# Multi-layer graph attention with edge features and per-destination softmax

A Trainium2 kernel in raw Bass, and a series of changes to it. Each change is traced through the code, then its result is given.

Each of L layers walks the edges as T columns of 128, in groups of four columns, blocks of 16 and super-blocks of 48. GpSimd gathers source-node features by indirect DMA into a ring of three `rows` buffers, the Scalar and Vector engines add the edge and destination columns, and TensorE transposes each group and multiplies it into edge features and attention scores. The Scalar and Vector engines turn the scores into exponential weights and scan the weighted rows along runs of edges with one destination; GpSimd then gathers each node's last entry from `u_tab` into `z`, from which the next node features are computed. The engine queues are ordered by semaphores: `src_rows` and `prod_done` guard the ring, `first_out`, `u_fixed` and `z_in` guard the tables, and `pace()` bounds the indirect DMAs by the counter `written`.

## The inputs

The reference program's inputs, by name, type and shape:

~~~text
x: float32 [3125, 32]
src: int32 [103125]
dst: int32 [103125]
edge_attr_32: float32 [103125, 32]
L0_gnn_W_ni: float32 [3, 32, 128]
L0_gnn_W_nj: float32 [3, 32, 128]
L0_gnn_W_fij: float32 [3, 32, 128]
L0_gnn_W_node: float32 [3, 32, 128]
L0_gnn_attn: float32 [3, 4, 32]
L0_gnn_bias: float32 [3, 128]
~~~

## The kernel

This version passes the check below. Parts that the changes do not touch are left out, as marked.

~~~python
from contextlib import ExitStack
import concourse.bass as bass
from concourse import mybir
F32 = mybir.dt.float32
I32 = mybir.dt.int32
ALU = mybir.AluOpType
ACT = mybir.ActivationFunctionType
AX = mybir.AxisListType
P = 128
GT = 4
SB = 16
SUBS = 3
SUP = SB * SUBS
RING = 3
QUEUED = 4
LEAD = 8
BIG = 1e38
FAR = float(1 << 20)
SLOPE = 0.2
def egat_kernel(nc, x, src, dst, edge_attr, W_ni, W_nj, W_fij, W_node, attn, bias, out):
    N, D = x.shape
    E = src.shape[0]
    L, H, _ = attn.shape
    HD = H * D
    C = D + 1
    K = C + 2 * D
    DST0, EF0 = C, C + D
    NG = -(-E // (P * GT))
    T = NG * GT
    NS = -(-T // SUP)
    NB = -(-T // SB)
    GB = SB // GT
    GS = SUP // GT
    FULL = E // T
    REST = E - FULL * T
    NQ = 125
    NCOL = N // NQ
    M = H + D
    W1 = SB + 1
    CH = C * H
    UR = CH + H
    HALF = [(0, D // 2), (D // 2, C)]
    assert NQ * NCOL == N and HD == P and FULL < P and E < P * T and NB == NS * SUBS
    def sup_w(s):
        return min(SUP, T - s * SUP)
    def sub_w(b):
        return min(SB, T - b * SB)
    def groups_to(q):
        l, s = divmod(q, NS)
        return l * NG + min((s + 1) * GS, NG)
    def scores_to(k):
        l, b = divmod(k, NB)
        return l * NG + min((b + 1) * GB, NG)
    nf_tab = nc.dram_tensor("nf_tab", (N, D), F32, kind="Internal").ap()
    ef_tab = nc.dram_tensor("ef_tab", (P * T, D), F32, kind="Internal").ap()
    edge_first = nc.dram_tensor("edge_first", (P * T, D), F32, kind="Internal").ap()
    u_tab = nc.dram_tensor("u_tab", (P * T, UR), F32, kind="Internal").ap()
    dst_tab = nc.dram_tensor("dst_tab", (P, T), F32, kind="Internal").ap()
    run_tab = nc.dram_tensor("run_tab", (N + 1, 1), F32, kind="Internal").ap()
    FULL16 = FULL // 16 * 16
    whole = [slice(a, b) for a, b in ((0, FULL16), (FULL16, FULL)) if b > a]
    NW = len(whole)
# ... lines 63 to 66 left out
    with ExitStack() as ctx:
        def sb(name, shape, dt=F32):
            return ctx.enter_context(nc.sbuf_tensor(name, shape, dt))
        def ps(name, shape):
            return ctx.enter_context(nc.psum_tensor(name, shape, F32))
        def sem(name):
            return ctx.enter_context(nc.semaphore(name))
        rows = [sb(f"rows{s}", [P, SUP * K]) for s in range(RING)]
        rows3 = [r[:, :].rearrange("p (t k) -> p t k", k=K) for r in rows]
        first_st = [sb(f"first_st{s}", [P, SUP * D]) for s in range(2)]
        first3 = [a[:, :].rearrange("p (t d) -> p t d", d=D) for a in first_st]
        ef_st = [sb(f"ef_st{s}", [P, SUP * D]) for s in range(2)]
        ef_st3 = [a[:, :].rearrange("p (t d) -> p t d", d=D) for a in ef_st]
        ef_new = sb("ef_new", [P, 2 * SUP * D])
        U = [sb(f"U{s}", [P, CH * W1]) for s in range(2)]
        mx = [sb(f"mx{s}", [P, H * W1]) for s in range(2)]
        mx3 = [a[:, :].rearrange("p (t h) -> p t h", h=H) for a in mx]
        up = [sb(f"up{s}", [P, SB * UR]) for s in range(2)]
        up3 = [a[:, :].rearrange("p (t c) -> p t c", c=UR) for a in up]
        sc = [sb(f"sc{s}", [P, H * SB]) for s in range(2)]
        sc3 = [a[:, :].rearrange("p (t h) -> p t h", h=H) for a in sc]
        e_dec = [sb(f"e_dec{s}", [P, H * W1]) for s in range(2)]
        ed3 = [a[:, :].rearrange("p (t h) -> p t h", h=H) for a in e_dec]
        e_wt = [sb(f"e_wt{s}", [P, H * SB]) for s in range(2)]
        xT = [sb(f"xT{s}", [P, GT * P]) for s in range(2)]
        f_low2 = sb("f_low", [P, 2 * GT * P])
        f_low = [f_low2[:, y * GT * P:(y + 1) * GT * P] for y in range(2)]
        lr2 = sb("lr", [P, 2 * GT * P])
        lr = [lr2[:, y * GT * P:(y + 1) * GT * P] for y in range(2)]
        src_sb = sb("src_sb", [P, T], I32)
        same = sb("same", [P, T])
        cut = sb("cut", [P, T])
        ident = sb("ident", [P, P])
        nf = sb("nf", [P, NCOL * D])
        nf3 = nf[0:NQ, :].rearrange("q (b d) -> q b d", d=D)
        x_sb = sb("x_sb", [NQ, NCOL * D])
        w_edge = [sb(f"w_edge{l}", [K, HD]) for l in range(L)]
        w_out = [sb(f"w_out{l}", [P, M]) for l in range(L)]
        w_node = [sb(f"w_node{l}", [P, D]) for l in range(L)]
        w_mean = sb("w_mean", [P, L * D])
        first_idx = sb("first_idx", [P, NCOL], I32)
        last_idx = sb("last_idx", [P, NCOL], I32)
        has_edge = sb("has_edge", [P, NCOL])
        d1_idx = sb("d1_idx", [P, 1], I32)
        joined = sb("joined", [P, P])
        apart = sb("apart", [P, P])
        end_get = sb("end_get", [P, 1], I32)
        end_put = sb("end_put", [P, 1], I32)
        nf_d1 = sb("nf_d1", [P, D])
        m_spread = sb("m_spread", [P, H * P])
        jw = sb("jw", [P, H * P])
        jwT = sb("jwT", [P, H * P])
        m_in = sb("m_in", [P, H])
        m_all = sb("m_all", [P, H])
        j_exp = sb("j_exp", [P, 2, H])
        j_wts = sb("j_wts", [P, 2, H])
        u_end = sb("u_end", [P, UR])
# ... lines 124 to 128 left out
        s4 = s_nd[0:NQ, :].rearrange("q (b d h) -> q b d h", h=H, d=D)
        xT_ps2 = ps("xT_ps", [P, 2 * GT * P])
        xT_ps = [xT_ps2[:, y * GT * P:(y + 1) * GT * P] for y in range(2)]
        f_ps = [ps(f"f_ps{s}", [P, GT * P]) for s in range(2)]
        o_ps = ps("o_ps", [P, GT * P])
        wide_ps = ps("wide_ps", [P, 2 * GT * P])
        dbc = [wide_ps[:, y * GT * P:(y + 1) * GT * P] for y in range(2)]
        wts = dbc[0][:, (C - D // 2) * W1:(C - D // 2) * W1 + H * SB]
        n_ps = wide_ps[0:NQ, 0:NCOL * D]
        runs_ps = ps("runs_ps", [P, GT * P])
        same_b = [runs_ps[:, s * SUP:(s + 1) * SUP] for s in range(2)]
        cut_b = [runs_ps[:, (2 + s) * SUP:(3 + s) * SUP] for s in range(2)]
        dcol = up[0][:, 0:T + 1].bitcast(I32)
        dcolf = up[1][:, 0:T + 1]
        xmp = jw[:, 0:P].bitcast(I32)
        first_f, next_f, node_f, part_f = (rden[:, a * NCOL:(a + 1) * NCOL] for a in range(4))
        mean = m_spread[0:NQ, 0:NCOL]
        var = m_spread[0:NQ, NCOL:2 * NCOL]
        xc = U[0][0:NQ, 0:NCOL * D].rearrange("q (b d) -> q b d", d=D)
        xsq = U[1][0:NQ, 0:NCOL * D].rearrange("q (b d) -> q b d", d=D)
        x3 = x_sb[:, :].rearrange("q (b d) -> q b d", d=D)
        below = z[:, 0:NCOL * P].rearrange("q (b p) -> q b p", p=P)
        pt = m_spread[:, 2 * NCOL:2 * NCOL + 8]
        slots = [a[:, c * T:(c + 1) * T] for a, n in
                 ((rows[1], SUP * K // T), (rows[2], SUP * K // T), (ef_new, 2 * SUP * D // T),
                  (U[0], CH * W1 // T), (U[1], CH * W1 // T), (z, NCOL * UR // T),
                  (s_nd, NCOL * HD // T), (f_low2, 1), (lr2, 1)) for c in range(n)]
        assert len(slots) >= NCOL
        zeroed = sem("zeroed")
        made = sem("made")
        dst_in = sem("dst_in")
        src_in = sem("src_in")
        x_in = sem("x_in")
        w_in = sem("w_in")
        w_made = sem("w_made")
        prep = sem("prep")
        lasts_t = sem("lasts_t")
        rooted = sem("rooted")
        dst_out = sem("dst_out")
        chunk_idx = sem("chunk_idx")
        chunk_in = [sem(f"chunk_in{w}") for w in range(5)]
        written = sem("written")
        counted = sem("counted")
        run_out = sem("run_out")
        run_in = sem("run_in")
        run_end_in = sem("run_end_in")
        normed = sem("normed")
        nf_ready = sem("nf_ready")
        tab_out = sem("tab_out")
        first_clear = sem("first_clear")
        first_out = sem("first_out")
        d1_in = sem("d1_in")
        src_rows = [[sem(f"src_rows{s}_{a}") for a in range(GS)] for s in range(RING)]
        ef_in = [sem(f"ef_in{s}") for s in range(2)]
        ef_clear = sem("ef_clear")
        ef_put = sem("ef_put")
        first_in = [sem(f"first_in{s}") for s in range(2)]
        sliced = sem("sliced")
        dst_spread = sem("dst_spread")
        turned = sem("turned")
        xT_ready = sem("xT_ready")
        f_ready = sem("f_ready")
        f_low_ready = sem("f_low_ready")
        lr_ready = sem("lr_ready")
        o_ready = sem("o_ready")
        sc_ready = sem("sc_ready")
        ef_ready = sem("ef_ready")
        ef_out = [sem(f"ef_out{s}") for s in range(2)]
        max_begun = sem("max_begun")
# ... lines 198 to 214 left out
        u_fixed = sem("u_fixed")
        z_in = [sem(f"z_in{a}") for a in range(3)]
        nd = sem("nd")
        s_turned = sem("s_turned")
        sT_ready = sem("sT_ready")
        n_ready = sem("n_ready")
        x_out = sem("x_out")
        groups = [range(g, min(g + GT, NCOL)) for g in range(0, NCOL, GT)]
        parts = [range(0, 2), range(2, 4), range(4, len(groups))]
        part_cols = [range(groups[p[0]][0], groups[p[-1]][-1] + 1) for p in parts]
        col_part = [a for a, cols in enumerate(part_cols) for _ in cols]
        NPART = len(parts)
        assert part_cols[2][0] * D == GT * P
        JS, NDS = 11, 3 * NPART
        WAVES = 5
        WCOLS = NCOL // WAVES
        DB = NQ
        DSTEP = -(-D // (GS - 3))
        WI = 16 * (5 + H)
        ENDJ = NG + 8
        REST_SUPS = -(-REST // SUP)
        def ef_loads(q):
            if q >= NS:
                return 1
            return NW + 1 if q < REST_SUPS else NW
        def ef_in_count(q):
            return 16 * sum(ef_loads(a) for a in range(q % 2, q + 1, 2))
        def visits(q, a):
            return sum((v % NS) * GS + a < NG for v in range(q % RING, q + 1, RING))
        def carry_of(u, w):
            return u[:, 0:CH * (w + 1)].rearrange("p (c t h) -> p c t h", t=w + 1, h=H)
        def ef_stores_to(q):
            return 16 * (q // 2 + 1)
        with nc.Block() as block:
            @block.sync
            def _(eng):
                def store_nf():
                    eng.dma_start(nf_tab.rearrange("(q b) c -> q (b c)", b=NCOL), nf[0:NQ, :]
                                  ).then_inc(tab_out, 16)
                def load_first(q):
                    s = q % NS
                    if q >= 2:
                        eng.wait_ge(dst_spread, (q - 1) * D)
                    eng.wait_ge(first_out, (q // NS + 1) * 16 * NCOL)
                    eng.dma_start(first_st[q % 2][:, 0:sup_w(s) * D],
                                  first_blk[:, s * SUP * D:(s * SUP + sup_w(s)) * D]
                                  ).then_inc(first_in[q % 2], 16)
                def load_ef(q):
                    l, s = divmod(q, NS)
                    w, to = sup_w(s), ef_st3[q % 2]
                    if q >= 2:
# ... lines 266 to 277 left out
                    else:
                        eng.wait_ge(ef_out[(q - NS) % 2], ef_stores_to(q - NS))
                        eng.dma_start(ef_st[q % 2][:, 0:w * D],
                                      ef_blk[:, s * SUP * D:(s * SUP + w) * D]
                                      ).then_inc(ef_in[q % 2], 16)
                def store_ef(q):
                    s = q % NS
                    w = sup_w(s)
                    eng.wait_ge(ef_ready, groups_to(q))
                    eng.dma_start(ef_blk[:, s * SUP * D:(s * SUP + w) * D],
                                  ef_new[:, (q % 2) * SUP * D:(q % 2 * SUP + w) * D]
                                  ).then_inc(ef_out[q % 2], 16)
                def store_u(k):
                    b = k % NB
                    eng.wait_ge(up_ready, 2 * k + 2)
                    w = sub_w(b)
                    eng.dma_start(u_blk[:, b * SB * UR:(b * SB + w) * UR], up[k % 2][:, 0:w * UR]
                                  ).then_inc(u_out[k % 2], 16)
# ... lines 296 to 307 left out
                for a in whole:
                    eng.dma_start(src_sb[a, :], src2[a, :]).then_inc(src_in, 16)
                eng.dma_start(src_sb[FULL:FULL + 1, 0:REST],
                              src[FULL * T:E].rearrange("(p t) -> p t", p=1)).then_inc(src_in, 16)
                eng.wait_ge(prep, 1)
# ... lines 313 to 339 left out
                for l in range(L):
                    q0, k0 = l * NS, l * NB
                    load_first(q0)
                    load_first(q0 + 1)
                    for s in range(NS):
                        if s and l < L - 1:
                            store_ef(q0 + s - 1)
                        if s + 2 < NS:
                            load_first(q0 + s + 2)
                            load_ef(q0 + s + 2)
                        for b in range(max(SUBS * s - 2, 0), SUBS * s + 1):
                            store_u(k0 + b)
                    if l < L - 1:
                        store_ef(q0 + NS - 1)
                    for b in range(SUBS * (NS - 1) + 1, NB):
                        store_u(k0 + b)
                    if l < L - 1:
                        load_ef(q0 + NS)
                        load_ef(q0 + NS + 1)
                        eng.wait_ge(nf_ready, (l + 2) * NPART)
                        store_nf()
                eng.wait_ge(nf_ready, (L + 1) * NPART + 1)
                eng.dma_start(out.rearrange("(q b) d -> q (b d)", b=NCOL), x_sb[:, :]
                              ).then_inc(x_out, 16)
                eng.wait_ge(x_out, 16)
            @block.gpsimd
            def _(eng):
                eng.iota(jw[:, 0:P].bitcast(I32), pattern=[[1, P]], base=0, channel_multiplier=-1
                         ).then_inc(made, 1)
                eng.iota(first_idx[:, :], pattern=[[1, NCOL]], base=0, channel_multiplier=NCOL
                         ).then_inc(made, 1)
                eng.iota(end_get[:, :], pattern=[[0, 1]], base=0, channel_multiplier=T
                         ).then_inc(made, 1)
                begun = [0]
                def pace():
                    if begun[0] >= QUEUED:
                        eng.wait_ge(written, begun[0] - QUEUED + 1)
                    begun[0] += 1
                eng.wait_ge(dst_out, 16)
                eng.wait_ge(chunk_idx, 1)
                eng.wait_ge(normed, 9)
                for b in range(NCOL):
                    pace()
                    eng.indirect_dma_start(slots[b], None, dst_tab[:, :],
                                           bass.IndirectOffsetOnAxis(
                                               ap=last_idx[:, b:b + 1], axis=0), engine_sem=written
                                           ).then_inc(chunk_in[b // WCOLS], 16)
                def gather_cols(l, cols):
                    for t in cols:
                        q, c = l * NS + t // SUP, t % SUP
                        if c == 0 and q >= RING:
                            eng.wait_ge(prod_done, (q - RING + 1) * SUBS)
                        n = l * NG + t // GT
                        if c % GT == 0 and n >= LEAD:
                            eng.wait_ge(turned, n - LEAD + 1)
                        if t == SUP and l == 0:
                            eng.wait_ge(counted, NCOL)
                        pace()
                        eng.indirect_dma_start(rows[q % RING][:, c * K:c * K + D], None,
                                               nf_tab[:, :],
                                               bass.IndirectOffsetOnAxis(
                                                   ap=src_sb[:, t:t + 1], axis=0), engine_sem=written
                                               ).then_inc(src_rows[q % RING][c // GT], 16)
                def scatter_first(l):
                    for b in range(NCOL):
                        if b == part_cols[col_part[b]][0]:
                            eng.wait_ge(nf_ready, l * NPART + (col_part[b] + 1))
                        pace()
                        eng.indirect_dma_start(edge_first[:, :],
                                               bass.IndirectOffsetOnAxis(
                                                   ap=first_idx[:, b:b + 1], axis=0),
                                               nf[:, b * D:(b + 1) * D], None,
                                               bounds_check=P * T - 1, oob_is_err=False, engine_sem=written
                                               ).then_inc(first_out, 16)
                def gather_d1(l):
                    eng.wait_ge(tab_out, l * 16 + 16)
                    pace()
                    eng.indirect_dma_start(nf_d1[:, :], None, nf_tab[:, :],
                                           bass.IndirectOffsetOnAxis(ap=d1_idx[:, 0:1], axis=0), engine_sem=written
                                           ).then_inc(d1_in, 16)
                eng.wait_ge(tab_out, 16)
                eng.wait_ge(src_in, 16 * (NW + 1))
                HEADC = 24
                gather_cols(0, range(HEADC))
                eng.wait_ge(run_out, 32)
                eng.wait_ge(prep, 14)
                pace()
                eng.indirect_dma_start(m_in[:, 0:1], None, run_tab[:, :],
                                       bass.IndirectOffsetOnAxis(ap=d1_idx[:, 0:1], axis=0), engine_sem=written
                                       ).then_inc(run_end_in, 16)
                eng.wait_ge(prep, 28)
                gather_d1(0)
                eng.wait_ge(first_clear, 16 * NS)
                scatter_first(0)
                gather_cols(0, range(HEADC, T))
                for l in range(L):
                    if l:
                        scatter_first(l)
                        gather_d1(l)
                        gather_cols(l, range(T))
                    kk = (l + 1) * NB
                    eng.wait_ge(u_out[0], 16 * ((kk + 1) // 2))
                    eng.wait_ge(u_out[1], 16 * (kk // 2))
                    pace()
                    eng.indirect_dma_start(u_end[:, :], None, u_tab[:, :],
                                           bass.IndirectOffsetOnAxis(ap=end_get[:, 0:1], axis=0), engine_sem=written
                                           ).then_inc(end_in, 16)
                    eng.wait_ge(j, l * JS + JS)
                    pace()
                    eng.indirect_dma_start(u_tab[:, :],
                                           bass.IndirectOffsetOnAxis(ap=end_put[:, 0:1], axis=0),
                                           u_end[:, :], None,
                                           bounds_check=P * T - 1, oob_is_err=False, engine_sem=written
                                           ).then_inc(u_fixed, 16)
                    eng.wait_ge(u_fixed, l * 16 + 16)
                    for b in range(NCOL):
                        pace()
                        eng.indirect_dma_start(z[:, b * UR:(b + 1) * UR], None,
                                               u_tab[:, :],
                                               bass.IndirectOffsetOnAxis(
                                                   ap=last_idx[:, b:b + 1], axis=0), engine_sem=written
                                               ).then_inc(z_in[col_part[b]], 16)
            @block.tensor
            def _(eng):
                eng.wait_ge(prep, 3)
                eng.transpose(f_ps[0][:, 0:P], jwT[:, 0:P], ident[:, :]).then_inc(lasts_t, 1)
                for l in range(L):
                    n0 = l * NG
                    def turn(g):
                        n, y = n0 + g, (n0 + g) % 2
                        q, a = l * NS + g // GS, g % GS
                        if a == 0:
                            eng.wait_ge(dst_spread, (q + 1) * D)
                            eng.wait_ge(ef_put, q + 1)
                        eng.wait_ge(src_rows[q % RING][a], visits(q, a) * 16 * GT)
                        if n >= 2:
                            eng.wait_ge(xT_ready, n - 1)
                        else:
                            eng.wait_ge(counted, NCOL)
                        for u in range(GT):
                            mm = eng.transpose(xT_ps[y][0:K, u * P:(u + 1) * P],
                                               rows3[q % RING][:, a * GT + u, :], ident[:, :])
                        mm.then_inc(turned, 1)
                    def edges(g):
                        n, y = n0 + g, (n0 + g) % 2
                        eng.wait_ge(xT_ready, n + 1)
                        if n >= 2:
                            eng.wait_ge(lr_ready, n - 1)
                        eng.matmul(f_ps[y][:, :], w_edge[l][:, :], xT[y][0:K, :],
                                   start=True, stop=True).then_inc(f_ready, 1)
                    def scores(g):
                        n, y = n0 + g, (n0 + g) % 2
                        eng.wait_ge(lr_ready, n + 1)
                        if n:
                            eng.wait_ge(sc_ready, n)
                            eng.wait_ge(ef_ready, min(n, (L - 1) * NG))
                        m = M if l < L - 1 else H
                        for u in range(GT):
                            mm = eng.matmul(o_ps[:, u * m:(u + 1) * m],
                                            lr[y][:, u * P:(u + 1) * P], w_out[l][:, 0:m],
                                            start=True, stop=True)
                        mm.then_inc(o_ready, 1)
                    eng.wait_ge(w_in, L * WI)
                    for g in range(-2, NG):
                        if g + 2 < NG:
                            turn(g + 2)
                        if 0 <= g + 1 < NG:
                            edges(g + 1)
                        if g >= 0:
# ... lines 509 to 528 left out
                    def node_turn(n):
                        for a, p in enumerate(parts):
                            if n == p[0]:
                                eng.wait_ge(nd, l * NDS + 3 * (a + 1))
                        if n >= 2:
                            eng.wait_ge(sT_ready, l * len(groups) + (n - 1))
                        for u, b in enumerate(groups[n]):
                            mm = eng.transpose(xT_ps[n % 2][:, u * DB:(u + 1) * DB],
                                               s_nd[0:NQ, b * HD:(b + 1) * HD],
                                               ident[0:NQ, 0:NQ])
                        mm.then_inc(s_turned, 1)
                    for n in range(len(groups)):
                        if any(n == p[0] for p in parts):
                            node_turn(n)
                        if not any(n == p[-1] for p in parts):
                            node_turn(n + 1)
                        eng.wait_ge(sT_ready, l * len(groups) + (n + 1))
                        for u, b in enumerate(groups[n]):
                            mm = eng.matmul(n_ps[:, b * D:(b + 1) * D],
# ... lines 548 to 552 left out
            def _(eng):
                eng.wait_ge(normed, 6)
                eng.activation(var, var, ACT.Sqrt).then_inc(rooted, 1)
                eng.wait_ge(zeroed, 4)
                for s in range(NS):
                    eng.dma_start(first_blk[:, s * SUP * D:(s * SUP + sup_w(s)) * D],
                                  first_st[0][:, 0:sup_w(s) * D]
                                  ).then_inc(first_clear, 16)
                eng.wait_ge(counted, NCOL)
                for l in range(L):
                    n0 = l * NG
                    def put_ef(s):
                        q, w = l * NS + s, sup_w(s)
                        eng.wait_ge(ef_in[q % 2], ef_in_count(q))
                        if q >= RING:
                            eng.wait_ge(turned, groups_to(q - RING))
                        eng.activation(rows3[q % RING][:, 0:w, EF0:K], ef_st3[q % 2][:, 0:w, :],
                                       ACT.Copy).then_inc(ef_put, 1)
                    def take_xT(g):
                        n, y = n0 + g, (n0 + g) % 2
                        eng.wait_ge(turned, n + 1)
                        if n >= 2:
                            eng.wait_ge(f_ready, n - 1)
                        eng.activation(xT[y][0:K, :], xT_ps[y][0:K, :], ACT.Copy
                                       ).then_inc(xT_ready, 1)
                    def lower(g):
                        n, y = n0 + g, (n0 + g) % 2
                        eng.wait_ge(f_ready, n + 1)
                        if n >= 2:
                            eng.wait_ge(lr_ready, n - 1)
                        eng.activation(f_low[y], f_ps[y][:, :], ACT.Copy, scale=SLOPE
                                       ).then_inc(f_low_ready, 1)
                    def take_scores(g):
                        n = n0 + g
                        k, i = l * NB + g // GB, g % GB
                        q, a = l * NS + g // GS, g % GS
                        m = M if l < L - 1 else H
                        if i == 0 and k >= 2:
                            eng.wait_ge(prod_done, k - 1)
                        eng.wait_ge(o_ready, n + 1)
                        o3 = o_ps[:, 0:GT * m].rearrange("p (t m) -> p t m", m=m)
                        eng.activation(sc3[k % 2][:, i * GT:(i + 1) * GT, :], o3[:, :, 0:H],
                                       ACT.Copy).then_inc(sc_ready, 1)
                        if l < L - 1:
                            if a == 0 and q >= 2:
                                eng.wait_ge(ef_out[q % 2], ef_stores_to(q - 2))
                            c = ((q % 2) * SUP + a * GT) * D
                            eng.activation(ef_new[:, c:c + GT * D]
                                           .rearrange("p (t d) -> p t d", d=D),
                                           o3[:, :, H:M], ACT.Copy).then_inc(ef_ready, 1)
                    def weigh(k):
                        n = H * sub_w(k % NB)
                        eng.wait_ge(expo_done, k * 3 + 3)
                        if k:
                            eng.wait_ge(sums_done, 4 * k - 1)
                        eng.activation(wts[:, 0:n], e_wt[k % 2][:, 0:n], ACT.Exp
                                       ).then_inc(wt_ready, 1)
                    def widen(k, h):
                        if 4 * k + h >= 2:
                            eng.wait_ge(sums_done, 4 * k + h - 1)
                        w, n = sub_w(k % NB) + 1, C - D // 2
                        eng.activation(dbc[h % 2][:, 0:n * w].rearrange("p (c t) -> p c t", t=w),
                                       ed3[k % 2][:, 0:w, h:h + 1].rearrange("p t o -> p o t")
                                       .broadcast_to([P, n, w]),
                                       ACT.Exp).then_inc(dbc_ready, 1)
                    def lay_out(k):
                        s = k % 2
                        if k >= 2:
                            eng.wait_ge(u_out[s], 16 * (k // 2))
                        eng.wait_ge(sums_done, 4 * k + 4)
                        w = sub_w(k % NB)
                        eng.activation(up3[s][:, 0:w, 0:CH].rearrange("p t (c h) -> p t c h", h=H),
                                       carry_of(U[s], w)[:, :, 1:w + 1, :]
                                       .rearrange("p c t h -> p t c h"),
                                       ACT.Copy).then_inc(up_ready, 1)
                        eng.activation(up3[s][:, 0:w, CH:UR], mx3[s][:, 1:w + 1, :],
                                       ACT.Copy).then_inc(up_ready, 1)
                    put_ef(0)
                    for g in range(-2, ENDJ):
                        k, i = l * NB + g // GB - 1, g % GB
                        mine = g >= GB and g // GB - 1 < NB
                        if mine and i == 3:
                            widen(k, 2)
                            widen(k, 3)
                        if g + 2 < NG:
                            take_xT(g + 2)
                        if 0 <= g + 1 < NG - 1:
                            lower(g + 1)
                        if 0 <= g < NG:
                            take_scores(g)
                        if mine and i == 0:
                            weigh(k)
                            widen(k, 0)
                            widen(k, 1)
                        if g + 1 == NG - 1:
                            lower(g + 1)
                        if i == 1 and g >= 2 * GB and g // GB - 2 < NB:
                            lay_out(k - 1)
                        if g >= 0 and g % GS == 2 and g // GS + 1 < NS:
                            put_ef(g // GS + 1)
                    eng.wait_ge(j, l * JS + 3)
# ... lines 654 to 656 left out
                    for n in range(len(groups)):
                        w = len(groups[n]) * DB
                        eng.wait_ge(s_turned, l * len(groups) + (n + 1))
                        if n >= 2:
                            eng.wait_ge(n_ready, l * len(groups) + (n - 1))
                        eng.activation(xT[n % 2][:, 0:w], xT_ps[n % 2][:, 0:w], ACT.Copy
                                       ).then_inc(sT_ready, 1)
            @block.vector
            def _(eng):
                def wide(ap, shape):
                    return ap.broadcast_to(shape)
                eng.memset(dcol, N).then_inc(zeroed, 1)
                eng.memset(src_sb[:, :], 0).then_inc(zeroed, 1)
                eng.wait_ge(zeroed, 2)
                eng.memset(dcol[0:1, 0:1], -1).then_inc(zeroed, 1)
# ... lines 672 to 722 left out
                eng.wait_ge(nf_ready, NPART)
                eng.memset(d1_idx[:, :], 0).then_inc(normed, 1)
                eng.tensor_copy(last_idx[:, :], part_f).then_inc(chunk_idx, 1)
                eng.tensor_tensor(same[:, :], dcolf[:, 1:T + 1], dcolf[:, 0:T], ALU.is_equal
                                  ).then_inc(prep, 1)
# ... lines 728 to 748 left out
                for b in range(NCOL):
                    if b % WCOLS == 0:
                        eng.wait_ge(chunk_in[b // WCOLS], 16 * WCOLS)
                    if b:
                        eng.wait_ge(counted, b)
# ... lines 754 to 760 left out
                eng.tensor_scalar(d1_idx[:, :], dcolf[:, 1:2], 1.0, float(N), ALU.add, ALU.min
                                  ).then_inc(prep, 1)
                eng.tensor_copy(m_in[:, 1:2], end_get[:, :]).then_inc(prep, 1)
                eng.tensor_scalar(m_in[:, 2:3], dcolf[:, 1:2], float(N - 1), None, ALU.min
                                  ).then_inc(prep, 1)
# ... lines 766 to 793 left out
                eng.scalar_tensor_tensor(end_put[:, :], m_in[:, 0:1], -1.0, pt[:, 3:4],
                                         ALU.add, ALU.add).then_inc(prep, 1)
                eng.tensor_copy(d1_idx[:, :], m_in[:, 2:3]).then_inc(prep, 1)
                eng.wait_ge(w_in, L * WI)
                for l in range(L):
# ... lines 799 to 801 left out
                for l in range(L):
                    n0, k0, q0 = l * NG, l * NB, l * NS
                    sums0 = k0
                    def slice_b(s):
                        q, w = q0 + s, sup_w(s)
                        if q >= 2:
                            eng.wait_ge(dst_spread, (q - 1) * D)
                            eng.wait_ge(expo_done, 3 * SUBS * (q - 1))
                        eng.tensor_copy(same_b[q % 2][:, 0:w], same[:, s * SUP:s * SUP + w]
                                        ).then_inc(sliced, 1)
                        eng.tensor_copy(cut_b[q % 2][:, 0:w], cut[:, s * SUP:s * SUP + w]
                                        ).then_inc(sliced, 1)
                    def spread_dst(s, ds):
                        q = q0 + s
                        if ds[0] == 0:
                            eng.wait_ge(first_in[q % 2], 16 * (q // 2 + 1))
                            if s == 0:
                                eng.wait_ge(d1_in, l * 16 + 16)
                            else:
                                eng.wait_ge(dst_spread, q * D)
                            if q >= RING:
                                eng.wait_ge(turned, groups_to(q - RING))
                        w = sup_w(s)
                        eng.wait_ge(sliced, 2 * q + 2)
# ... lines 826 to 832 left out
                    def leaky(g):
                        n, y = n0 + g, (n0 + g) % 2
                        eng.wait_ge(f_low_ready, n + 1)
                        if n >= 2:
                            eng.wait_ge(o_ready, n - 1)
                        eng.tensor_tensor(lr[y], f_ps[y][:, :], f_low[y], ALU.max
                                          ).then_inc(lr_ready, 1)
# ... lines 840 to 892 left out
                    def add_up(b, h):
                        k, s, w = k0 + b, (k0 + b) % 2, sub_w(b) + 1
                        uh = U[s][:, 0:CH * w].rearrange("p (x h) -> p h x", h=H)[:, h, :]
                        eng.wait_ge(dbc_ready, 4 * k + h + 1)
                        if h == 0:
                            eng.wait_ge(prod_done, k + 1)
                            eng.wait_ge(carried, k + 1)
                        for c0, c1 in HALF:
                            last = eng.tensor_tensor_scan(
                                uh[:, c0 * w:c1 * w], dbc[h % 2][:, 0:(c1 - c0) * w],
                                uh[:, c0 * w:c1 * w], 0.0, ALU.mult, ALU.add)
                        last.then_inc(sums_done, 1)
# ... lines 905 to 977 left out
                    for a, cols in enumerate(part_cols):
                        c, n = slice(cols[0], cols[-1] + 1), len(cols)
                        eng.wait_ge(z_in[a], (l + 1) * 16 * n)
                        eng.reciprocal(rden3[:, c, :], z3[:, c, HD:HD + H]).then_inc(nd, 1)
                        eng.wait_ge(nd, l * NDS + (3 * a + 1))
# ... lines 983 to 987 left out
                        eng.tensor_tensor(s4[:, c, :, :],
                                          z3[:, c, 0:HD].rearrange("q b (d h) -> q b d h", h=H),
                                          wide(rden3[:, c, :]
                                               .rearrange("q b (o h) -> q b o h", o=1),
                                               [NQ, n, D, H]), ALU.mult).then_inc(nd, 1)
                        eng.wait_ge(n_ready, l * len(groups) + (parts[a][-1] + 1))
                        eng.tensor_copy(nf3[:, c, :],
                                        n_ps[:, c.start * D:c.stop * D]
# ... lines 996 to 999 left out
_INS = ['x', 'src', 'dst', 'edge_attr_32', 'L0_gnn_W_ni', 'L0_gnn_W_nj', 'L0_gnn_W_fij',
        'L0_gnn_W_node', 'L0_gnn_attn', 'L0_gnn_bias']
def kernel(**inputs):
# ... lines 1003 to 1008 left out
    for name in _INS:
        a = _np.ascontiguousarray(inputs[name])
        arrays[f"in_{name}_dram"] = a
        args.append(nc.dram_tensor(f"in_{name}_dram", a.shape, _mybir.dt.from_np(a.dtype),
                                   kind="ExternalInput").ap())
    args.append(nc.dram_tensor("out_0_dram", inputs['x'].shape, _mybir.dt.float32,
# ... lines 1015 to 1019 left out
~~~

## The check

Each version is built for the chip and then run in the instruction-level simulator with its race detector on. The run must end, and the outputs must be finite and agree with the reference within bounds. A version can fail by a data race (a PSUM bank conflict among them), a semaphore race, a deadlock, NaN or inf, wrong values, a read of memory that it has not written, or a refusal by the build. The simulator fills memory that was never written with NaN and refuses most reads of bytes that still belong to an earlier tile.

## Change 1, to the kernel above

~~~diff
--- before.py
+++ after.py
@@ -13,7 +13,6 @@
 SUP = SB * SUBS
 RING = 3
 QUEUED = 4
-LEAD = 8
 BIG = 1e38
 FAR = float(1 << 20)
 SLOPE = 0.2
@@ -389,9 +388,6 @@
                         q, c = l * NS + t // SUP, t % SUP
                         if c == 0 and q >= RING:
                             eng.wait_ge(prod_done, (q - RING + 1) * SUBS)
-                        n = l * NG + t // GT
-                        if c % GT == 0 and n >= LEAD:
-                            eng.wait_ge(turned, n - LEAD + 1)
                         if t == SUP and l == 0:
                             eng.wait_ge(counted, NCOL)
                         pace()
@@ -440,16 +436,14 @@
                     kk = (l + 1) * NB
                     eng.wait_ge(u_out[0], 16 * ((kk + 1) // 2))
                     eng.wait_ge(u_out[1], 16 * (kk // 2))
-                    pace()
                     eng.indirect_dma_start(u_end[:, :], None, u_tab[:, :],
-                                           bass.IndirectOffsetOnAxis(ap=end_get[:, 0:1], axis=0), engine_sem=written
+                                           bass.IndirectOffsetOnAxis(ap=end_get[:, 0:1], axis=0)
                                            ).then_inc(end_in, 16)
                     eng.wait_ge(j, l * JS + JS)
-                    pace()
                     eng.indirect_dma_start(u_tab[:, :],
                                            bass.IndirectOffsetOnAxis(ap=end_put[:, 0:1], axis=0),
                                            u_end[:, :], None,
-                                           bounds_check=P * T - 1, oob_is_err=False, engine_sem=written
+                                           bounds_check=P * T - 1, oob_is_err=False
                                            ).then_inc(u_fixed, 16)
                     eng.wait_ge(u_fixed, l * 16 + 16)
                     for b in range(NCOL):
~~~

The change drops `LEAD` and the wait on `turned` in `gather_cols`, and issues the `u_end` gather and the `u_tab` scatter without `pace()` and `engine_sem=written`. Two things are to be checked: whether the wait on `prod_done` alone orders every read of a `rows` slot before the gather that overwrites it, and whether `begun` still counts exactly the DMAs that increment `written`.

The source-node features gathered into a slot `rows[q % RING]` have two readers: the transposes in `turn`, and the Vector engine's weighting of the rows, counted in `prod_done` once per block of 16 columns; `add_up` waits for `k + 1` before it scans block k. The gather into super-block q waits for `(q - RING + 1) * SUBS`, three counts for each super-block up to q - 3, which held the slot before. The weights in `wts` come from `weigh(k)`, which follows `take_scores` in the Scalar queue, behind `o_ready`, `lr_ready`, `f_ready`, `xT_ready` and `turned`. `wts` is refilled only behind `sums_done`, so behind `prod_done`: that count covers both readers.

`pace()` and `engine_sem=written` stay together on the DMAs of `slots`, `rows`, `m_in`, `nf_d1`, `edge_first` and `z`. Before paced DMA i, from 0, i increments are due and the wait asks for i - 3. The `u_end` gather and `u_tab` scatter leave both sums; full counts on `u_out`, `j` and `u_fixed` order them.

Verdict: it passes the check.

Result: the version passed the check.

## Change 2, to the kernel above

~~~diff
--- before.py
+++ after.py
@@ -389,22 +389,17 @@
                         q, c = l * NS + t // SUP, t % SUP
                         if c == 0 and q >= RING:
                             eng.wait_ge(prod_done, (q - RING + 1) * SUBS)
-                        n = l * NG + t // GT
-                        if c % GT == 0 and n >= LEAD:
-                            eng.wait_ge(turned, n - LEAD + 1)
                         if t == SUP and l == 0:
                             eng.wait_ge(counted, NCOL)
-                        pace()
                         eng.indirect_dma_start(rows[q % RING][:, c * K:c * K + D], None,
                                                nf_tab[:, :],
                                                bass.IndirectOffsetOnAxis(
-                                                   ap=src_sb[:, t:t + 1], axis=0), engine_sem=written
+                                                   ap=src_sb[:, t:t + 1], axis=0)
                                                ).then_inc(src_rows[q % RING][c // GT], 16)
                 def scatter_first(l):
                     for b in range(NCOL):
                         if b == part_cols[col_part[b]][0]:
                             eng.wait_ge(nf_ready, l * NPART + (col_part[b] + 1))
-                        pace()
                         eng.indirect_dma_start(edge_first[:, :],
                                                bass.IndirectOffsetOnAxis(
                                                    ap=first_idx[:, b:b + 1], axis=0),
~~~

The change removes the wait on `turned`, `pace()` and `engine_sem=written` from `gather_cols`, and removes the `pace()` call from `scatter_first`. Two things are to be checked: whether every later wait in `pace()` on `written` can be met and protects no data by its exact count, and whether `prod_done` and `src_rows` alone order the gathers into `rows` against that buffer's readers.

`pace()` stays on `slots`, `m_in`, `nf_d1`, `u_end`, `u_tab` and `z`, each with `engine_sem=written`. The scatters into `edge_first` keep `engine_sem=written` without `pace()`, so each layer adds NCOL increments that `begun` never counts; the gathers into `rows` touch neither. Before paced DMA i, from 0, at least i increments are due and the wait asks for i - 3, so it is met. Even an exact i - 3 leaves the newest DMAs uncovered; data waits on full sums, such as `16 * NCOL` per layer on `first_out`.

`turn` waits for `visits(q, a) * 16 * GT` on `src_rows`, 64 per visit: all four gathers. The slot's next gathers wait for `prod_done` at `(q - RING + 1) * SUBS`. The product counted there uses `wts`, refilled only behind `sums_done` and so behind `prod_done`. `weigh` writes `wts` after `take_scores`, which stands behind `o_ready`, `lr_ready`, `f_ready`, `xT_ready` and `turned`. So super-block q - 3 has been transposed and multiplied before it is overwritten.

Verdict: it passes the check.

Result: the version passed the check.

## Change 3, on top of change 1

~~~diff
--- before.py
+++ after.py
@@ -166,7 +166,6 @@
         dst_out = sem("dst_out")
         chunk_idx = sem("chunk_idx")
         chunk_in = [sem(f"chunk_in{w}") for w in range(5)]
-        written = sem("written")
         counted = sem("counted")
         run_out = sem("run_out")
         run_in = sem("run_in")
@@ -369,49 +368,55 @@
                          ).then_inc(made, 1)
                 eng.iota(end_get[:, :], pattern=[[0, 1]], base=0, channel_multiplier=T
                          ).then_inc(made, 1)
-                begun = [0]
-                def pace():
-                    if begun[0] >= QUEUED:
-                        eng.wait_ge(written, begun[0] - QUEUED + 1)
-                    begun[0] += 1
+                def pace(landed, count):
+                    if count > QUEUED:
+                        eng.wait_ge(landed, 16 * (count - QUEUED))
+                def pace_group(l, g):
+                    if g >= 2:
+                        q, a = l * NS + (g - 2) // GS, (g - 2) % GS
+                        eng.wait_ge(src_rows[q % RING][a], visits(q, a) * 16 * GT)
+                    elif g == 1 and l:
+                        eng.wait_ge(d1_in, (l + 1) * 16)
+                    elif l:
+                        eng.wait_ge(first_out, (l + 1) * 16 * NCOL - 32)
                 eng.wait_ge(dst_out, 16)
                 eng.wait_ge(chunk_idx, 1)
                 eng.wait_ge(normed, 9)
                 for b in range(NCOL):
-                    pace()
+                    pace(chunk_in[b // WCOLS], b % WCOLS)
                     eng.indirect_dma_start(slots[b], None, dst_tab[:, :],
                                            bass.IndirectOffsetOnAxis(
-                                               ap=last_idx[:, b:b + 1], axis=0), engine_sem=written
+                                               ap=last_idx[:, b:b + 1], axis=0)
                                            ).then_inc(chunk_in[b // WCOLS], 16)
                 def gather_cols(l, cols):
                     for t in cols:
                         q, c = l * NS + t // SUP, t % SUP
                         if c == 0 and q >= RING:
                             eng.wait_ge(prod_done, (q - RING + 1) * SUBS)
+                        if c % GT == 0:
+                            pace_group(l, t // GT)
                         if t == SUP and l == 0:
                             eng.wait_ge(counted, NCOL)
-                        pace()
                         eng.indirect_dma_start(rows[q % RING][:, c * K:c * K + D], None,
                                                nf_tab[:, :],
                                                bass.IndirectOffsetOnAxis(
-                                                   ap=src_sb[:, t:t + 1], axis=0), engine_sem=written
+                                                   ap=src_sb[:, t:t + 1], axis=0)
                                                ).then_inc(src_rows[q % RING][c // GT], 16)
                 def scatter_first(l):
                     for b in range(NCOL):
                         if b == part_cols[col_part[b]][0]:
                             eng.wait_ge(nf_ready, l * NPART + (col_part[b] + 1))
-                        pace()
+                        pace(first_out, l * NCOL + b)
                         eng.indirect_dma_start(edge_first[:, :],
                                                bass.IndirectOffsetOnAxis(
                                                    ap=first_idx[:, b:b + 1], axis=0),
                                                nf[:, b * D:(b + 1) * D], None,
-                                               bounds_check=P * T - 1, oob_is_err=False, engine_sem=written
+                                               bounds_check=P * T - 1, oob_is_err=False
                                                ).then_inc(first_out, 16)
                 def gather_d1(l):
                     eng.wait_ge(tab_out, l * 16 + 16)
-                    pace()
                     eng.indirect_dma_start(nf_d1[:, :], None, nf_tab[:, :],
-                                           bass.IndirectOffsetOnAxis(ap=d1_idx[:, 0:1], axis=0), engine_sem=written
+                                           bass.IndirectOffsetOnAxis(ap=d1_idx[:, 0:1], axis=0)
                                            ).then_inc(d1_in, 16)
                 eng.wait_ge(tab_out, 16)
                 eng.wait_ge(src_in, 16 * (NW + 1))
@@ -419,9 +424,8 @@
                 gather_cols(0, range(HEADC))
                 eng.wait_ge(run_out, 32)
                 eng.wait_ge(prep, 14)
-                pace()
                 eng.indirect_dma_start(m_in[:, 0:1], None, run_tab[:, :],
-                                       bass.IndirectOffsetOnAxis(ap=d1_idx[:, 0:1], axis=0), engine_sem=written
+                                       bass.IndirectOffsetOnAxis(ap=d1_idx[:, 0:1], axis=0)
                                        ).then_inc(run_end_in, 16)
                 eng.wait_ge(prep, 28)
                 gather_d1(0)
@@ -447,11 +451,13 @@
                                            ).then_inc(u_fixed, 16)
                     eng.wait_ge(u_fixed, l * 16 + 16)
                     for b in range(NCOL):
-                        pace()
+                        a, n = col_part[b], b - part_cols[col_part[b]][0]
+                        if n > QUEUED:
+                            eng.wait_ge(z_in[a], 16 * (l * len(part_cols[a]) + n - QUEUED))
                         eng.indirect_dma_start(z[:, b * UR:(b + 1) * UR], None,
                                                u_tab[:, :],
                                                bass.IndirectOffsetOnAxis(
-                                                   ap=last_idx[:, b:b + 1], axis=0), engine_sem=written
+                                                   ap=last_idx[:, b:b + 1], axis=0)
                                                ).then_inc(z_in[col_part[b]], 16)
             @block.tensor
             def _(eng):
~~~

The change removes `written` and paces the indirect DMAs by waits on their completion semaphores, adding `pace_group` to `gather_cols`. Two things are to be checked: whether the waits for part of the count on `first_out` and `z_in` are sound while several DMAs increment the same semaphore, and whether every `pace_group` wait names a count that already issued DMAs will reach.

`scatter_first(0)` waits for `nf_ready` at b = 0 and then issues the scatters of columns 0 to 7, each adding 16 to the one semaphore `first_out`. `pace(first_out, l * NCOL + b)` is silent up to a count of 4; at b = 5 it waits for `16 * (count - QUEUED)`, which is 16. Five scatters, b = 0 to 4, can then be in flight. The Trainium skill's page on DMA says that a DMA's 16 comes from engines that finish independently, and that two DMAs in flight on one semaphore fill each other's count. So the 16 can come from any of the five, and the wait names none of them.

`load_first` waits for all `16 * NCOL`, so no data rests on this wait and a chip's values would be unharmed; the rule on semaphores is broken. The `z_in` waits repeat the fault at n = 5, later on the same queue. `pace_group` asks only for counts that issued DMAs reach, the full 64 of group g - 2 for instance, so nothing hangs before the race.

Verdict: it fails with a semaphore race.

Result: the version failed with a semaphore race.

~~~text
SemaphoreRace: Pool (I-984) waits for semaphore $125 first_out >= 16, which can be met by Pool (I-969) (incremented it to 16) and also by Pool (I-981) (incremented it to 80): on hardware the wait may pass after either.
~~~

## Change 4, on top of change 2

~~~diff
--- before.py
+++ after.py
@@ -13,7 +13,6 @@
 SUP = SB * SUBS
 RING = 3
 QUEUED = 4
-LEAD = 8
 BIG = 1e38
 FAR = float(1 << 20)
 SLOPE = 0.2
@@ -391,15 +390,17 @@
                             eng.wait_ge(prod_done, (q - RING + 1) * SUBS)
                         if t == SUP and l == 0:
                             eng.wait_ge(counted, NCOL)
+                        pace()
                         eng.indirect_dma_start(rows[q % RING][:, c * K:c * K + D], None,
                                                nf_tab[:, :],
                                                bass.IndirectOffsetOnAxis(
-                                                   ap=src_sb[:, t:t + 1], axis=0)
+                                                   ap=src_sb[:, t:t + 1], axis=0), engine_sem=written
                                                ).then_inc(src_rows[q % RING][c // GT], 16)
                 def scatter_first(l):
                     for b in range(NCOL):
                         if b == part_cols[col_part[b]][0]:
                             eng.wait_ge(nf_ready, l * NPART + (col_part[b] + 1))
+                        pace()
                         eng.indirect_dma_start(edge_first[:, :],
                                                bass.IndirectOffsetOnAxis(
                                                    ap=first_idx[:, b:b + 1], axis=0),
@@ -448,11 +449,10 @@
                                            ).then_inc(u_fixed, 16)
                     eng.wait_ge(u_fixed, l * 16 + 16)
                     for b in range(NCOL):
-                        pace()
                         eng.indirect_dma_start(z[:, b * UR:(b + 1) * UR], None,
                                                u_tab[:, :],
                                                bass.IndirectOffsetOnAxis(
-                                                   ap=last_idx[:, b:b + 1], axis=0), engine_sem=written
+                                                   ap=last_idx[:, b:b + 1], axis=0)
                                                ).then_inc(z_in[col_part[b]], 16)
             @block.tensor
             def _(eng):
~~~

The change restores `pace()` and `engine_sem=written` in `gather_cols` and `pace()` in `scatter_first`, removes both from the `z` gathers, and deletes `LEAD`. Two things are to be checked: whether the DMAs counted in `begun` are exactly those that increment `written`, and whether `u_fixed` and `z_in` alone order the unpaced gathers into `z` against the scatter before them and their readers.

Seven places call `pace()`: the gathers into `slots`, `rows`, `m_in`, `nf_d1` and `u_end`, and the scatters into `edge_first` and `u_tab`. Each names `engine_sem=written`; `scatter_first` had kept it in the version it starts from. When `scatter_first(0)` begins, NCOL + 24 + 1 + 1 DMAs stand in both sums, and its first wait asks for NCOL + 23. The `z` gathers add to neither side, so later layers keep that distance and every wait is met.

Before the `z` gathers the Pool queue waits for `u_fixed` at `l * 16 + 16`. One scatter per layer adds 16, so this is the full count and its data has landed in `u_tab`. The Vector engine waits for `z_in[a]` at `(l + 1) * 16 * n`, with n gathers of 16 in each layer, again the full count. In the next layer `scatter_first` waits for `nf_ready` of all three parts. Those node features come from `n_ps`, whose chain starts in `node_turn` behind `nd` at `l * NDS + 3 * (a + 1)`, after the last read of that part of `z`.

Verdict: it passes the check.

Result: the version passed the check.

## Change 5, on top of change 1

~~~diff
--- before.py
+++ after.py
@@ -92,6 +92,7 @@
         f_low = [f_low2[:, y * GT * P:(y + 1) * GT * P] for y in range(2)]
         lr2 = sb("lr", [P, 2 * GT * P])
         lr = [lr2[:, y * GT * P:(y + 1) * GT * P] for y in range(2)]
+        rest = sb("rest", [P, 32])
         src_sb = sb("src_sb", [P, T], I32)
         same = sb("same", [P, T])
         cut = sb("cut", [P, T])
@@ -166,7 +167,7 @@
         dst_out = sem("dst_out")
         chunk_idx = sem("chunk_idx")
         chunk_in = [sem(f"chunk_in{w}") for w in range(5)]
-        written = sem("written")
+        rested = sem("rested")
         counted = sem("counted")
         run_out = sem("run_out")
         run_in = sem("run_in")
@@ -369,49 +370,55 @@
                          ).then_inc(made, 1)
                 eng.iota(end_get[:, :], pattern=[[0, 1]], base=0, channel_multiplier=T
                          ).then_inc(made, 1)
-                begun = [0]
-                def pace():
-                    if begun[0] >= QUEUED:
-                        eng.wait_ge(written, begun[0] - QUEUED + 1)
-                    begun[0] += 1
+                def pace(landed, count):
+                    if count > QUEUED:
+                        eng.wait_ge(landed, 16 * (count - QUEUED))
+                def pace_group(l, g):
+                    if g >= 2:
+                        q, a = l * NS + (g - 2) // GS, (g - 2) % GS
+                        eng.wait_ge(src_rows[q % RING][a], visits(q, a) * 16 * GT)
+                    elif g == 1 and l:
+                        eng.wait_ge(d1_in, (l + 1) * 16)
+                    elif l:
+                        eng.wait_ge(first_out, (l + 1) * 16 * NCOL - 32)
                 eng.wait_ge(dst_out, 16)
                 eng.wait_ge(chunk_idx, 1)
                 eng.wait_ge(normed, 9)
                 for b in range(NCOL):
-                    pace()
+                    pace(chunk_in[b // WCOLS], b % WCOLS)
                     eng.indirect_dma_start(slots[b], None, dst_tab[:, :],
                                            bass.IndirectOffsetOnAxis(
-                                               ap=last_idx[:, b:b + 1], axis=0), engine_sem=written
+                                               ap=last_idx[:, b:b + 1], axis=0)
                                            ).then_inc(chunk_in[b // WCOLS], 16)
                 def gather_cols(l, cols):
                     for t in cols:
                         q, c = l * NS + t // SUP, t % SUP
                         if c == 0 and q >= RING:
                             eng.wait_ge(prod_done, (q - RING + 1) * SUBS)
+                        if c % GT == 0:
+                            pace_group(l, t // GT)
                         if t == SUP and l == 0:
                             eng.wait_ge(counted, NCOL)
-                        pace()
                         eng.indirect_dma_start(rows[q % RING][:, c * K:c * K + D], None,
                                                nf_tab[:, :],
                                                bass.IndirectOffsetOnAxis(
-                                                   ap=src_sb[:, t:t + 1], axis=0), engine_sem=written
+                                                   ap=src_sb[:, t:t + 1], axis=0)
                                                ).then_inc(src_rows[q % RING][c // GT], 16)
                 def scatter_first(l):
                     for b in range(NCOL):
                         if b == part_cols[col_part[b]][0]:
                             eng.wait_ge(nf_ready, l * NPART + (col_part[b] + 1))
-                        pace()
+                        pace(first_out, l * NCOL + b)
                         eng.indirect_dma_start(edge_first[:, :],
                                                bass.IndirectOffsetOnAxis(
                                                    ap=first_idx[:, b:b + 1], axis=0),
                                                nf[:, b * D:(b + 1) * D], None,
-                                               bounds_check=P * T - 1, oob_is_err=False, engine_sem=written
+                                               bounds_check=P * T - 1, oob_is_err=False
                                                ).then_inc(first_out, 16)
                 def gather_d1(l):
                     eng.wait_ge(tab_out, l * 16 + 16)
-                    pace()
                     eng.indirect_dma_start(nf_d1[:, :], None, nf_tab[:, :],
-                                           bass.IndirectOffsetOnAxis(ap=d1_idx[:, 0:1], axis=0), engine_sem=written
+                                           bass.IndirectOffsetOnAxis(ap=d1_idx[:, 0:1], axis=0)
                                            ).then_inc(d1_in, 16)
                 eng.wait_ge(tab_out, 16)
                 eng.wait_ge(src_in, 16 * (NW + 1))
@@ -419,9 +426,8 @@
                 gather_cols(0, range(HEADC))
                 eng.wait_ge(run_out, 32)
                 eng.wait_ge(prep, 14)
-                pace()
                 eng.indirect_dma_start(m_in[:, 0:1], None, run_tab[:, :],
-                                       bass.IndirectOffsetOnAxis(ap=d1_idx[:, 0:1], axis=0), engine_sem=written
+                                       bass.IndirectOffsetOnAxis(ap=d1_idx[:, 0:1], axis=0)
                                        ).then_inc(run_end_in, 16)
                 eng.wait_ge(prep, 28)
                 gather_d1(0)
@@ -447,11 +453,13 @@
                                            ).then_inc(u_fixed, 16)
                     eng.wait_ge(u_fixed, l * 16 + 16)
                     for b in range(NCOL):
-                        pace()
+                        a, n = col_part[b], b - part_cols[col_part[b]][0]
+                        if n > QUEUED:
+                            eng.wait_ge(z_in[a], 16 * (l * len(part_cols[a]) + n - QUEUED))
                         eng.indirect_dma_start(z[:, b * UR:(b + 1) * UR], None,
                                                u_tab[:, :],
                                                bass.IndirectOffsetOnAxis(
-                                                   ap=last_idx[:, b:b + 1], axis=0), engine_sem=written
+                                                   ap=last_idx[:, b:b + 1], axis=0)
                                                ).then_inc(z_in[col_part[b]], 16)
             @block.tensor
             def _(eng):
~~~

The change replaces `written` with waits on the DMAs' completion semaphores, adds `pace_group`, and declares a buffer `rest` and a semaphore `rested`. Two things are to be checked: whether the waits for part of the count on `first_out` and `z_in` are sound while several DMAs increment the same semaphore, and whether `rest` and `rested` can be allocated and left without any use.

All scatters of a layer add 16 each to the single semaphore `first_out`. In layer 0 the call `pace(first_out, l * NCOL + b)` passes b itself, and its wait begins above `QUEUED`, at b = 5, with the value 16 * (5 - 4) = 16. Columns 0 to 7 belong to part 0 and have no `nf_ready` wait between them, so the scatters of b = 0 to 4 can all be outstanding. By the Trainium skill's DMA page each of them raises the count through engines that finish independently, and an early part of one DMA fills the count meant for another. A level of 16 therefore identifies no single scatter: the semaphore race lies in this wait. Only pacing hangs on it, since `load_first` waits for the full `16 * NCOL`, so a chip's data would be intact. `z_in` has the same fault at n = 5, met later in the queue.

`rest` takes 32 floats, 128 bytes per partition, and `rested` takes the place of `written`. No line reads, writes, increments or awaits either, so they change nothing.

Verdict: it fails with a semaphore race.

Result: the version failed with a semaphore race.

~~~text
SemaphoreRace: Pool (I-984) waits for semaphore $126 first_out >= 16, which can be met by Pool (I-969) (incremented it to 16) and also by Pool (I-981) (incremented it to 80): on hardware the wait may pass after either.
~~~

## Change 6, on top of change 1

~~~diff
--- before.py
+++ after.py
@@ -12,7 +12,7 @@
 SUBS = 3
 SUP = SB * SUBS
 RING = 3
-QUEUED = 4
+LEAD = 8
 BIG = 1e38
 FAR = float(1 << 20)
 SLOPE = 0.2
@@ -92,6 +92,7 @@
         f_low = [f_low2[:, y * GT * P:(y + 1) * GT * P] for y in range(2)]
         lr2 = sb("lr", [P, 2 * GT * P])
         lr = [lr2[:, y * GT * P:(y + 1) * GT * P] for y in range(2)]
+        rest = sb("rest", [P, 32])
         src_sb = sb("src_sb", [P, T], I32)
         same = sb("same", [P, T])
         cut = sb("cut", [P, T])
@@ -166,7 +167,7 @@
         dst_out = sem("dst_out")
         chunk_idx = sem("chunk_idx")
         chunk_in = [sem(f"chunk_in{w}") for w in range(5)]
-        written = sem("written")
+        rested = sem("rested")
         counted = sem("counted")
         run_out = sem("run_out")
         run_in = sem("run_in")
@@ -369,49 +370,44 @@
                          ).then_inc(made, 1)
                 eng.iota(end_get[:, :], pattern=[[0, 1]], base=0, channel_multiplier=T
                          ).then_inc(made, 1)
-                begun = [0]
-                def pace():
-                    if begun[0] >= QUEUED:
-                        eng.wait_ge(written, begun[0] - QUEUED + 1)
-                    begun[0] += 1
                 eng.wait_ge(dst_out, 16)
                 eng.wait_ge(chunk_idx, 1)
                 eng.wait_ge(normed, 9)
                 for b in range(NCOL):
-                    pace()
                     eng.indirect_dma_start(slots[b], None, dst_tab[:, :],
                                            bass.IndirectOffsetOnAxis(
-                                               ap=last_idx[:, b:b + 1], axis=0), engine_sem=written
+                                               ap=last_idx[:, b:b + 1], axis=0)
                                            ).then_inc(chunk_in[b // WCOLS], 16)
                 def gather_cols(l, cols):
                     for t in cols:
                         q, c = l * NS + t // SUP, t % SUP
                         if c == 0 and q >= RING:
                             eng.wait_ge(prod_done, (q - RING + 1) * SUBS)
+                        n = l * NG + t // GT
+                        if c % GT == 0 and n >= LEAD:
+                            eng.wait_ge(turned, n - LEAD + 1)
                         if t == SUP and l == 0:
                             eng.wait_ge(counted, NCOL)
-                        pace()
                         eng.indirect_dma_start(rows[q % RING][:, c * K:c * K + D], None,
                                                nf_tab[:, :],
                                                bass.IndirectOffsetOnAxis(
-                                                   ap=src_sb[:, t:t + 1], axis=0), engine_sem=written
+                                                   ap=src_sb[:, t:t + 1], axis=0)
                                                ).then_inc(src_rows[q % RING][c // GT], 16)
+                        eng.memset(rest[:, :], 0)
                 def scatter_first(l):
                     for b in range(NCOL):
                         if b == part_cols[col_part[b]][0]:
                             eng.wait_ge(nf_ready, l * NPART + (col_part[b] + 1))
-                        pace()
                         eng.indirect_dma_start(edge_first[:, :],
                                                bass.IndirectOffsetOnAxis(
                                                    ap=first_idx[:, b:b + 1], axis=0),
                                                nf[:, b * D:(b + 1) * D], None,
-                                               bounds_check=P * T - 1, oob_is_err=False, engine_sem=written
+                                               bounds_check=P * T - 1, oob_is_err=False
                                                ).then_inc(first_out, 16)
                 def gather_d1(l):
                     eng.wait_ge(tab_out, l * 16 + 16)
-                    pace()
                     eng.indirect_dma_start(nf_d1[:, :], None, nf_tab[:, :],
-                                           bass.IndirectOffsetOnAxis(ap=d1_idx[:, 0:1], axis=0), engine_sem=written
+                                           bass.IndirectOffsetOnAxis(ap=d1_idx[:, 0:1], axis=0)
                                            ).then_inc(d1_in, 16)
                 eng.wait_ge(tab_out, 16)
                 eng.wait_ge(src_in, 16 * (NW + 1))
@@ -419,9 +415,8 @@
                 gather_cols(0, range(HEADC))
                 eng.wait_ge(run_out, 32)
                 eng.wait_ge(prep, 14)
-                pace()
                 eng.indirect_dma_start(m_in[:, 0:1], None, run_tab[:, :],
-                                       bass.IndirectOffsetOnAxis(ap=d1_idx[:, 0:1], axis=0), engine_sem=written
+                                       bass.IndirectOffsetOnAxis(ap=d1_idx[:, 0:1], axis=0)
                                        ).then_inc(run_end_in, 16)
                 eng.wait_ge(prep, 28)
                 gather_d1(0)
@@ -447,11 +442,10 @@
                                            ).then_inc(u_fixed, 16)
                     eng.wait_ge(u_fixed, l * 16 + 16)
                     for b in range(NCOL):
-                        pace()
                         eng.indirect_dma_start(z[:, b * UR:(b + 1) * UR], None,
                                                u_tab[:, :],
                                                bass.IndirectOffsetOnAxis(
-                                                   ap=last_idx[:, b:b + 1], axis=0), engine_sem=written
+                                                   ap=last_idx[:, b:b + 1], axis=0)
                                                ).then_inc(z_in[col_part[b]], 16)
             @block.tensor
             def _(eng):
~~~

The change removes `written` and `pace()`, restores the `LEAD` wait on `turned`, and follows each gather in `gather_cols` with a memset of a new buffer `rest`. Two things are to be checked: whether successive memsets of `rest` are ordered with no semaphore between them, and whether the indirect DMAs issued without `pace()` are ordered against their readers by their completion semaphores alone.

`gather_cols(0, range(HEADC))` issues 24 gathers, each followed by `eng.memset(rest[:, :], 0)`, which writes the same 32 columns on 128 partitions every time. The memset has no `.then_inc`, and `rested` is never incremented or awaited. Between t = 0 and t = 1 the Pool queue passes no wait: c is 1, so the lines on `prod_done` and `turned` are not taken, and t is not `SUP`. The Trainium skill's GPSIMD page says that completion gates only what waits on an instruction's semaphore and does not hold back the next Pool instruction. The second write of `rest` is thus unordered against the first, a data race under the check. On a chip each core serves its own 16 partitions in turn, the value is 0 both times and nothing reads `rest`, so no harm follows there.

The unpaced DMAs are covered: `chunk_in` is awaited at `16 * WCOLS`, `src_rows` at `visits(q, a) * 16 * GT`, `first_out` at `16 * NCOL` per layer and `z_in` at `(l + 1) * 16 * n`, all full counts. The memsets decide.

Verdict: it fails with a data race.

Result: the version failed with a data race.

~~~text
RaceCondition: Single-core race (core 0)
WRITE(rest) without proper synchronization with prior op WRITE(rest) which is Pool instruction #35, but this WRITE is only synchronized with Pool instructions through #8.
Prior Instruction I-882 :  PL Memset out=[dt.float32@rest_set:[[32, 128], [1, 32]]] mode=Const constant=0 
Current Instruction I-886 :  PL Memset out=[dt.float32@rest_set:[[32, 128], [1, 32]]] mode=Const constant=0 
~~~
